# A change to a kernel

A Trainium2 kernel in raw Bass. Each change is traced through the code before it is run; then its result is given, and at the end why.

## The inputs

From the reference program:

~~~python
kernel_name = 'mk_adaln_ffn_d2_seqx_r4_a8d78d'
~~~

The reference program's inputs, by name, type and shape:

~~~text
x: float32 [8, 512, 256]
itok_B_0_3: int32 [8]
itok_B_0_8: int32 [8]
L0_cond_lora_A: float32 [4, 16, 256]
L0_cond_lora_B: float32 [4, 256, 16]
L0_cond_lang_embed: float32 [4, 256]
L0_ffn_clip_x: float32 [1]
L0_ffn_clip_down: float32 [1]
L0_ffn_w_gate: float32 [704, 256]
L0_ffn_w_up: float32 [704, 256]
L0_ffn_w_down: float32 [256, 704]
L1_cond_W1: float32 [10, 256, 64]
L1_cond_b1: float32 [10, 64]
L1_cond_W2: float32 [10, 64, 256]
L1_cond_b2: float32 [10, 256]
L1_cond_gamma: float32 [10, 256]
L1_cond_beta: float32 [10, 256]
L1_ffn_Wr: float32 [256, 9]
L1_ffn_Wg: float32 [9, 256, 704]
L1_ffn_Wu: float32 [9, 256, 704]
L1_ffn_Wd: float32 [9, 704, 256]
~~~

## The kernel

This version passes the check below. Parts that the changes do not touch are left out, as marked.

~~~python
from contextlib import ExitStack
import concourse.bass as bass
from concourse import mybir
P = 128
T = 4096
H = 256
I = 704
NB = 8
E = 9
REG = T + P
TILES = T * 2 // P + E - 1
DUMMY = E * REG
ROWS = DUMMY + P
PAY = 260
EW = 4 * I + 6 * H
MAGIC = 12582912.0
ALU = mybir.AluOpType
ACT = mybir.ActivationFunctionType
F32 = mybir.dt.float32
BF16 = mybir.dt.bfloat16
I32 = mybir.dt.int32
F16 = mybir.dt.float16
AX = mybir.AxisListType.X
AXY = mybir.AxisListType.XY
RMAX = bass.bass_isa.ReduceOp.max
CW = [P] * 5 + [I - 5 * P]
PW = [2 * I, 2 * I, 6 * H]
EXPO = 0x7F800000
SLOT = 6 * H
class Queues:
    def __init__(self, nc, ctx):
        self.nc, self.ctx = nc, ctx
        self.lists = {k: [] for k in ("pe", "act", "dve", "pool", "sp")}
        self.sems, self.count = {}, {}
        self.seen = {k: {} for k in self.lists}
    def wait(self, eng, marks):
        for name, value in marks:
            if self.seen[eng].get(name, 0) < value:
                self.seen[eng][name] = value
                s = self.sems[name]
                self.lists[eng].append(lambda e, s=s, v=value: e.wait_ge(s, v))
    def put(self, eng, name, waits, build, by=1):
        self.wait(eng, [w for w in waits if w is not None])
        if name is None:
            self.lists[eng].append(build)
            return None
        if name not in self.sems:
            self.sems[name] = self.ctx.enter_context(self.nc.semaphore("s_" + name))
            self.count[name] = 0
        self.count[name] += by
        s = self.sems[name]
        self.lists[eng].append(lambda e: build(e).then_inc(s, by))
        return (name, self.count[name])
    def dma(self, eng, name, waits, build):
        return self.put(eng, name, waits, build, 16)
def build_program(nc, x, xT, id0, id1, loraA, loraB, emb, clips, wg, wu, wd, W1, b1, W2, b2, gam, bet,
                  Wr, Wg, Wu, Wd, out):
    ctx = ExitStack()
    with ctx:
        q = Queues(nc, ctx)
        put, dma = q.put, q.dma
        Ws = nc.dram_tensor("halves", (E, P, EW), F32, kind="Internal").ap()
        Xs = nc.dram_tensor("rows", (ROWS, PAY), F32, kind="Internal").ap()
        big = ctx.enter_context(nc.sbuf_tensor("big", [P, E * EW], F32))
        small = ctx.enter_context(nc.sbuf_tensor("small", [P, 14000], F32))
        ps = ctx.enter_context(nc.psum_tensor("ps", [P, 8, 512], F32))
# ... lines 67 to 69 left out
        def carve(base, at, shape, dt=F32):
            n = 1
            for s in shape:
                n *= s
            words = n if dt not in (BF16, F16) else (n + 1) // 2
            v = base[:, at[0]:at[0] + words]
            at[0] += words
            if dt != F32:
                v = v.bitcast(dt)
            if dt in (BF16, F16):
                v = v[:, 0:n]
            if len(shape) == 2:
                v = v.rearrange("p (a b) -> p a b", a=shape[0])
            if len(shape) == 3:
                v = v.rearrange("p (a b c) -> p a b c", a=shape[0], b=shape[1])
            return v
        a = [0]
        ident = carve(small, a, [P])
        onesf = carve(small, a, [P])
        identb = carve(small, a, [P], BF16)
        tri = carve(small, a, [P], BF16)
        onesb = carve(small, a, [P], BF16)
        D4 = carve(small, a, [4, E])
        RB = carve(small, a, [E])
        base = carve(small, a, [E])
        mhalf = carve(small, a, [2])
        pcol = carve(small, a, [1])
        io72 = carve(small, a, [TILES])
        offI = carve(small, a, [TILES], I32)
        rowI = carve(small, a, [TILES], I32)
        rowF = carve(small, a, [TILES])
        slotF = carve(small, a, [TILES])
        ids = carve(small, a, [16], I32)
        cl = carve(small, a, [2])
        sig = carve(small, a, [2])
        sc = carve(small, a, [16])
        swg = carve(small, a, [3, 6])
        rwg = carve(small, a, [3, 6])
        cs = carve(small, a, [2, 6])
        mx = carve(small, a, [NB])
        hmx = carve(small, a, [NB])
        SD = carve(small, a, [H])
        wdT = carve(small, a, [6, H], BF16)
# ... lines 113 to 121 left out
        AT = carve(small, a, [NB, 32])
        BT = carve(small, a, [NB, H])
        embS = carve(small, a, [NB, 2])
        tT = carve(small, a, [2, 512])
        xq = carve(small, a, [2, 1024], BF16)
# ... lines 127 to 130 left out
        dg = carve(small, a, [P])
        assert a[0] <= 14000, a
        a = [common]
        W1S = carve(small, a, [3, P])
# ... lines 135 to 139 left out
        hq = carve(big, a7, [2, 6, 256], BF16)
        x1 = carve(big, a7, [3, 512])
# ... lines 142 to 161 left out
        pk = carve(small, a, [8])
        OH = carve(small, a, [2, 36], BF16)
# ... lines 164 to 166 left out
        GE = carve(small, a, [TILES, E])
        GA = carve(small, a, [TILES, E])
# ... lines 169 to 171 left out
        U = [carve(small, a, [TILES]) for _ in range(3)]
# ... lines 173 to 195 left out
        k0 = put("pool", "const", [], lambda e: e.memset(ident, 0.0))
# ... lines 197 to 200 left out
        k0 = put("pool", "const", [], lambda e: e.memset(padT, 0.0))
# ... lines 202 to 215 left out
        k0 = put("pool", "const", [k0], lambda e: e.iota(padT[:, 259:260].bitcast(I32), [[0, 1]], base=T,
                 channel_multiplier=1))
# ... lines 218 to 221 left out
        kedge = put("dve", "edge", [], lambda e: e.memset(stu[64:128, 5, :], 1.0))
        pieces = [(e_, j) for e_ in (4, 5, 6, 7, 8, 0, 1, 2, 3) for j in range(3)]
        EARLY = 12
        hl, stored = {}, {}
        def slot_in(n):
            o = n * SLOT if n < EARLY else 8 * 3072 + ((n - EARLY) % 3) * SLOT
            return bigf[:, o:o + PW[pieces[n][1]]]
        def col(v, n):
            c = 3 * pieces[n][0] + pieces[n][1]
            return v[:, c:c + 1]
        def halves_out(n):
# ... lines 233 to 240 left out
            return hi.bitcast(F16), lo.bitcast(F16)
        def half_load(n, waits):
            e_, j = pieces[n]
            v, nm = slot_in(n), f"hl{n if n < EARLY else n % 6}"
            if j < 2:
                hl["in", n] = dma("sp", nm, waits, lambda e: e.dma_start(v, (Wg, Wu)[j][e_]))
            else:
                v3 = v.rearrange("p (c n) -> p c n", c=6)
                dma("sp", nm, waits, lambda e: e.dma_start(v3[:, 0:5, :], Wd[e_, 0:640].rearrange("(c p) n -> p c n", p=P)))
                for r in range(2):
                    hl["in", n] = dma("sp", nm, [], lambda e, r=r: e.dma_start(v3[64 * r:64 * r + 64, 5, :], Wd[e_, 640:704]))
        def half_sum(n, waits, dve=False):
            v = slot_in(n)
            w = PW[pieces[n][1]]
# ... lines 255 to 259 left out
            else:
                m = put("act", "hsum", [hl["in", n], hl.get(("junk",)), *waits], lambda e: e.activation(
                    junk, v, ACT.Abs, accum_out=col(wsum, n)))
                hl["junk",] = m
            m = put("pool", "htop", [m], lambda e: e.partition_all_reduce(col(wtop, n), col(wsum, n), P, RMAX))
            hl["top", n] = m
        def pow2(name, waits, top, un, scl):
            m = put("dve", name, waits, lambda e: e.tensor_scalar(un.bitcast(I32), top.bitcast(I32), EXPO, None, ALU.bitwise_and))
            m = put("dve", name, [m], lambda e: e.tensor_scalar(un, un, 2.0 ** -100, 2.0 ** -14, ALU.max, ALU.mult))
            return put("dve", name, [m], lambda e: e.reciprocal(scl, un))
        def half_scale(n):
            hl["sc", n] = pow2("hsc", [hl["top", n]], col(wtop, n), col(wun, n), col(wsc, n))
        def half_hi(n, waits=()):
            hl["hi", n] = put("act", "hhi", [hl["sc", n], stored.get(n - 4), *waits], lambda e: e.activation(
                halves_out(n)[0], slot_in(n), ACT.Copy, scale=col(wsc, n)))
        def half_lo(n):
            e_, j = pieces[n]
            w = PW[j]
            hi, lo = halves_out(n)
            hl["lo", n] = m = put("dve", "hlo", [hl["hi", n]], lambda e: e.scalar_tensor_tensor(
                lo, slot_in(n), col(wsc, n), hi, ALU.mult, ALU.subtract))
            if j == 2:
                hl["lo", n] = m = put("dve", "hlo", [m], lambda e: e.tensor_copy(lo[64:128, 5 * H:6 * H], hi[64:128, 5 * H:6 * H]))
            if n >= EARLY:
                return
            o = (EARLY + n % 4) * SLOT
            ov = bigf[:, o:o + w].rearrange("p (a n) -> p a n", a=2)
            dv = Ws[e_].rearrange("p (a n) -> p a n", a=2)[:, :, j * I:j * I + w // 2]
            stored[n] = dma("sp", f"hst{n % 4}", [m], lambda e: e.dma_start(dv, ov))
        dma("sp", "ids", [], lambda e: e.dma_start(ids[0:1, 0:8], id0))
        lid = dma("sp", "ids", [], lambda e: e.dma_start(ids[0:1, 8:16], id1))
        def load_w(name, dst, src):
            dma("sp", name, [], lambda e: e.dma_start(dst[:, 0:5, :], src[0:640].rearrange("(c p) h -> p c h", p=P)))
            return dma("sp", name, [], lambda e: e.dma_start(dst[0:64, 5, :], src[640:704]))
# ... lines 294 to 296 left out
        def load_x(b, waits):
            lx.append(dma("sp", f"xin{b % 2}", waits, lambda e: e.dma_start(
                xin[:, b % 2], xT[:, :, 512 * b:512 * b + 512].rearrange("c p n -> p c n"))))
        lora = []
        def load_lora(b):
            def three(e):
                v = e.value_load(ids[0:1, b:b + 1], min_val=0, max_val=3)
                s = q.sems[f"lora{b}"]
                e.dma_start(AT[:, b:b + 1, :], loraA[bass.ds(v, 1)].rearrange("a p k -> p a k")).then_inc(s, 16)
                e.dma_start(BT[0:16, b:b + 1, :], loraB[bass.ds(v, 1)].rearrange("a r d -> r a d")).then_inc(s, 16)
                return e.dma_start(embS[:, b:b + 1, :], emb[bass.ds(v, 1)].rearrange("a p k -> p a k"))
            q.sems[f"lora{b}"] = ctx.enter_context(nc.semaphore(f"s_lora{b}"))
# ... lines 309 to 349 left out
        ev = {}
        turned = {}
        kq = {}
        def quant(j):
            st, landed = ((stg, lg), (stu, lu), (std, ld))[j]
            kq[j] = quant_w(j, st, (6, 6, 2)[j], qd if j == 2 else qg, landed, turned.get(j - 1))
# ... lines 356 to 388 left out
        kmx = expand(0)
        stages = [[], [], []]
        order = iter(range(EARLY))
        kd = None
        for i in range(2, NB + 1):
            stages = [[n for _, n in zip(range(1 if i == 2 else 2), order)], stages[0], stages[1]]
            summed, scaled, split = stages
            if i < NB:
                project(i)
            for n in (2 * i - 2, 2 * i - 1):
                if n < EARLY:
                    half_load(n, [])
            for n in scaled:
                half_scale(n)
            for n in split:
                half_lo(n)
            if i == 3:
                quant(2)
            for n in scaled[0:1]:
                half_hi(n)
            kmx = expand(i - 1)
            for n in scaled[1:]:
                half_hi(n)
            for k, n in enumerate(summed):
                half_sum(n, [kq[1]], k == 1)
            if i <= 3:
                turn(i - 1)
            if i == NB:
                lwr = dma("sp", "wr", [], lambda e: e.dma_start(WrS, Wr))
                lpad = dma("sp", "pad", [k0], lambda e: e.dma_start(out[T:T + P, :], padT[:, 0:H]))
                lpad = dma("sp", "pad", [k0], lambda e: e.dma_start(Xs[DUMMY:DUMMY + P, :], padT))
        ev = ev[2]
        for k in range(2):
            kd = put("dve", "dg", [kq[2], kid, kd], lambda e, k=k: e.tensor_scalar(dg, ident, swg[:, 2, k:k + 1], None, ALU.mult))
            kd = put("pe", "dgp", [kd, ev], lambda e, k=k: e.matmul(ps[:, 6, P * k:P * k + P], onesf, dg, start=True, stop=True))
        ksd = put("dve", "dg", [kd], lambda e: e.tensor_copy(SD, ps[:, 6, 0:H]))
        ksig = put("act", "sig", [lcl], lambda e: e.activation(sig, cl, ACT.Sigmoid))
        def scale(col, parts, mark, n):
            m = put("dve", "sc", [mark], lambda e: e.tensor_reduce(sc[:, col:col + 1], parts, AX, ALU.max))
            m = put("pool", "par", [m], lambda e: e.partition_all_reduce(sc[:, col + 1:col + 2], sc[:, col:col + 1], P, RMAX))
            m = put("dve", "sc", [m, ksig], lambda e: e.tensor_scalar(sc[:, col:col + 1], sc[:, col + 1:col + 2],
                                                                    sig[:, n:n + 1], 1.0 / 127.0, ALU.mult, ALU.mult))
            return put("dve", "sc", [m], lambda e: e.reciprocal(sc[:, col + 1:col + 2], sc[:, col:col + 1]))
        kx = scale(0, mx, kmx, 0)
        for j in range(2):
            kcs = put("dve", "cs", [kx], lambda e, j=j: e.tensor_scalar(cs[:, j, :], swg[:, j, :], sc[:, 0:1], None, ALU.mult))
        S = 16
        first_done = [pc[NB - 1], tdone[NB - 1], cdone[NB - 1]]
        tk = {}
        def mk(kind, s):
            return tk[kind, s] if s >= 0 else None
        def load_l1(b):
            def params(e):
                v = e.value_load(ids[0:1, 8 + b:9 + b], min_val=0, max_val=9)
                r, s_ = b % 3, q.sems[f"par{b % 3}"]
                e.dma_start(W1S[:, r:r + 1, :], W1[bass.ds(v, 1)].rearrange("a p k -> p a k")).then_inc(s_, 16)
                e.dma_start(b1S[0:64, r:r + 1, :], b1[bass.ds(v, 1)].rearrange("a p k -> p a k")).then_inc(s_, 16)
                e.dma_start(W2S[0:64, r:r + 1, :], W2[bass.ds(v, 1)].rearrange("a p k -> p a k")).then_inc(s_, 16)
                e.dma_start(W2S[64:65, r, :], b2[bass.ds(v, 1)]).then_inc(s_, 16)
                e.dma_start(gS[:, r, :], gam[bass.ds(v, 1)].partition_broadcast(P)).then_inc(s_, 16)
                return e.dma_start(bS[:, r, :], bet[bass.ds(v, 1)].partition_broadcast(P))
            name = f"par{b % 3}"
            if name not in q.sems:
                q.sems[name] = ctx.enter_context(nc.semaphore("s_" + name))
                q.count[name] = 0
            q.count[name] += 80
            tk["par", b] = dma("sp", name, [*(first_done if b < 3 else []), mk("beta", 2 * b - 5)], params)
        def load_xk(s):
            tk["xk", s] = dma("sp", f"xk{s % 2}", [*(first_done if s < 2 else []), mk("x1", s - 2)], lambda e: e.dma_start(
                xk[:, s % 2, :].rearrange("p (t n) -> p t n", t=2),
                x[256 * s:256 * s + 256, :].rearrange("(t p) n -> p t n", p=P)))
# ... lines 460 to 462 left out
        for s in range(2):
            load_xk(s)
        xqd, gu_use = {}, {}
        sil, prod, freeu = {}, {}, {}
        def quant_x(b):
            m = put("act", "xm", [kx, cdone[b]], lambda e: e.activation(cT[:, b, :], cT[:, b, :], ACT.Copy, bias=MAGIC,
                                                                       scale=sc[:, 1:2]))
            m = put("dve", "xq", [m, gu_use.get(b - 2)], lambda e: e.tensor_scalar(
                xq[:, b % 2, :], cT[:, b, :], MAGIC + 127.0, MAGIC, ALU.min, ALU.subtract))
            xqd[b] = put("dve", "xq", [m], lambda e: e.tensor_scalar(xq[:, b % 2, :], xq[:, b % 2, :], -128.0, None,
                                                                     ALU.max))
        quant_x(0)
        for n in stages[0]:
            half_scale(n)
        for n in stages[1]:
            half_lo(n)
        for n in stages[0]:
            half_hi(n)
        for n in stages[0]:
            half_lo(n)
        halved = [[hl["lo", 2 * b], hl["lo", 2 * b + 1]] if b < 6 else [stored[2 * b - 4], stored[2 * b - 3]] for b in range(NB)]
        n = 0
        for b in range(NB):
            for c in range(6):
                w, s = P, n % 4
                first = [kz, cdone[NB - 1], ev, ksd, tdone[NB - 1], xqd[b]]
                for j, wT in enumerate((wgT, wuT)):
                    for k in range(2):
                        m = put("pe", "gu", [*first, (sil if j == 0 else freeu).get(n - 4)],
                                lambda e, j=j, k=k, wT=wT, w=w, s=s, b=b, c=c: e.matmul(
                                    ps[0:w, 4 * j + s, :], wT[:, k, P * c:P * c + w],
                                    xq[:, b % 2, 512 * k:512 * k + 512], start=(k == 0), stop=(k == 1)))
                gu_use[b] = m
                sil[n] = put("act", "sil", [m, kcs, prod.get(n - 4)], lambda e, w=w, s=s, c=c: e.activation(
                    sgb[0:w, s, :], ps[0:w, s, :], ACT.Silu, scale=cs[0:w, 0, c:c + 1]))
                if c in (0, 2, 4):
                    freeu[n] = k = put("act", "ub", [m, kcs, prod.get(n - 4)], lambda e, s=s, c=c, n_=n // 2: e.activation(
                        ub[:, n_ % 2, :], ps[:, 4 + s, :], ACT.Copy, scale=cs[:, 1, c:c + 1]))
                    prod[n] = put("pool", "prodp", [k, sil[n], *halved[b]], lambda e, s=s, c=c, b=b, n_=n // 2: e.tensor_tensor(
                        hB[:, b, c, :], ub[:, n_ % 2, :], sgb[:, s, :], ALU.mult))
                    pooled = prod[n]
                else:
                    freeu[n] = prod[n] = put("dve", "prod", [sil[n], m, kedge, *halved[b]], lambda e, w=w, s=s, c=c, b=b: e.scalar_tensor_tensor(
                        hB[0:w, b, c, :], ps[0:w, 4 + s, :], cs[0:w, 1, c:c + 1], sgb[0:w, s, :], ALU.mult, ALU.mult))
                n += 1
                if c == 1 and b + 1 < NB:
                    quant_x(b + 1)
            khm = put("dve", "hmx", [prod[n - 1], pooled], lambda e, b=b: e.tensor_reduce(hmx[:, b:b + 1], hB[:, b], AXY, ALU.max,
                                                                                 apply_absolute_value=True))
        kh = scale(2, hmx, khm, 1)
        ksd = put("dve", "dg", [kh, ksd], lambda e: e.tensor_scalar(SD, SD, sc[:, 2:3], None, ALU.mult))
        l0 = [kh, gu_use[NB - 1], sil[n - 1]]
        wload = []
        def load_expert(e_, a, z, waits):
            at_ = pieces.index((e_, 0))
            wload.append(dma("sp", f"ew{len(wload)}", [*waits, *(stored[at_ + j] for j in range(3))],
                             lambda e: e.dma_start(bigf[:, e_ * EW + a:e_ * EW + z], Ws[e_][:, a:z])))
        def zone_free(n):
            e_, j = pieces[n]
            return None if e_ == 8 else mk("hq", 2 * ((e_ * EW + EW // 2 + j * I + PW[j] // 2 - 1) // 3072) + 1)
        def st_hy(s):
            v = hB[:, s // 2, :, 256 * (s % 2):256 * (s % 2) + 256]
            tk["hy", s] = put("act", "hy", [kh], lambda e: e.activation(v, v, ACT.Copy, bias=MAGIC, scale=sc[:, 3:4]))
        def st_hq(s):
            v = hB[:, s // 2, :, 256 * (s % 2):256 * (s % 2) + 256]
            m = put("dve", "hq", [mk("hy", s), mk("pd", s - 2), *l0], lambda e: e.tensor_scalar(
                hq[:, s % 2], v, MAGIC + 127.0, MAGIC, ALU.min, ALU.subtract))
            tk["hq", s] = put("dve", "hq", [m], lambda e: e.tensor_scalar(
                hq[:, s % 2], hq[:, s % 2], -128.0, None, ALU.max))
        def st_down(s):
            for t in range(2):
                for c in range(6):
                    w = CW[c]
                    tk["pd", s] = put("pe", "pd", [*l0, mk("hq", s), mk("x1", s - 2)], lambda e, t=t, c=c, w=w: e.matmul(
                        ps[:, s % 2, 256 * t:256 * t + 256], hq[0:w, s % 2, c, P * t:P * t + P], wdT[0:w, c, :],
                        start=(c == 0), stop=(c == 5)))
        def st_x1(s):
            v = x1[:, s % 3, :]
            m = put("dve", "x1", [mk("pd", s), ksd, mk("y", s - 3), mk("xst", s - 3)], lambda e: e.tensor_tensor(
                v.rearrange("p (t n) -> p t n", t=2), ps[:, s % 2, :].rearrange("p (t n) -> p t n", t=2),
                SD.rearrange("p (a n) -> p a n", a=1).to_broadcast([P, 2, H]), ALU.mult))
            tk["x1", s] = put("dve", "x1", [m, mk("xk", s)], lambda e: e.tensor_tensor(v, v, xk[:, s % 2, :], ALU.add))
        def st_xst(s):
            v = x1[:, s % 3, :]
            tk["xst", s] = dma("sp", f"xst{s % 3}", [tk["x1", s]], lambda e: e.dma_start(
                out[256 * s:256 * s + 256, :].rearrange("(t p) n -> p t n", p=P), v.rearrange("p (t n) -> p t n", t=2)))
        def st_px(s):
            for t in range(2):
                for k in range(2):
                    m = put("pe", "px", [tk["x1", s], mk("x1T", s - 1)], lambda e, t=t, k=k: e.transpose(
                        ps[:, 2, 256 * k + P * t:256 * k + P * t + P], x1[:, s % 3, 256 * t + P * k:256 * t + P * k + P], ident))
            tk["px", s] = m
        def st_x1T(s):
            tk["x1T", s] = put("act", "x1T", [mk("px", s), mk("hd", s - 2)], lambda e: e.activation(x1T[:, s % 2, :], ps[:, 2, :], ACT.Copy))
        def st_hd(s):
            b = s // 2
            for k in range(2):
                tk["hd", s] = put("pe", "hd", [mk("x1T", s), mk("par", b), mk("relu", s - 1)], lambda e, k=k: e.matmul(
                    ps[0:64, 3, 0:256], W1S[:, b % 3, 64 * k:64 * k + 64], x1T[:, s % 2, 256 * k:256 * k + 256],
                    start=(k == 0), stop=(k == 1)))
        def st_relu(s):
            b = s // 2
            tk["relu", s] = put("act", "relu", [tk["hd", s], mk("par", b), mk("ad", s - 2)], lambda e: e.activation(
                hT1[0:64, s % 2, :], ps[0:64, 3, 0:256], ACT.Relu, bias=b1S[0:64, b % 3, :]))
        def st_ad(s):
            b = s // 2
            for t in range(2):
                tk["ad", s] = put("pe", "ad", [tk["relu", s], kone, mk("par", b), mk("y", s - 1)], lambda e, t=t: e.matmul(
                    ps[:, 4, 256 * t:256 * t + 256], hT1[0:65, s % 2, P * t:P * t + P], W2S[0:65, b % 3, :],
                    start=True, stop=True))
        def st_ln(s):
            r = s % 2
            tk["y", s] = put("dve", "y", [tk["ad", s], mk("gam", s - 2)], lambda e: e.tensor_tensor(
                yb[:, r, :], ps[:, 4, :], x1[:, s % 3, :], ALU.add))
            for t in range(2):
                m = put("dve", "bn", [tk["y", s]], lambda e, t=t: e.bn_stats(st6[:, r, t, :], yb[:, r, 256 * t:256 * t + 256]))
# ... lines 579 to 581 left out
            m = put("dve", "bn", [], lambda e: e.tensor_scalar(vpe[:, r, :], mv[:, r, :, 1], 1e-5, None, ALU.add))
            m = put("pool", "rstd", [m, mk("nrm", s - 2)], lambda e: e.tensor_tensor(
                rstd[:, r, :], vpe[:, r, :], mhalf, ALU.pow))
            tk["rstd", s] = put("pool", "rstd", [m], lambda e: e.tensor_tensor(
                nb[:, r, :], nm[:, r, :], rstd[:, r, :], ALU.mult))
        def st_nrm(s):
            r = s % 2
            for t in range(2):
                tk["nrm", s] = put("act", "nrm", [mk("rstd", s)], lambda e, t=t: e.activation(
                    yb[:, r, 256 * t:256 * t + 256], yb[:, r, 256 * t:256 * t + 256], ACT.Identity,
                    bias=nb[:, r, t:t + 1], scale=rstd[:, r, t:t + 1]))
        def st_aff(s):
            b, r = s // 2, s % 2
            pv = pay[b % 3][:, 2 * r:2 * r + 2, :]
            y3 = yb[:, r, :].rearrange("p (t n) -> p t n", t=2)
            g3 = gS[:, b % 3:b % 3 + 1, :].to_broadcast([P, 2, H])
            b3 = bS[:, b % 3:b % 3 + 1, :].to_broadcast([P, 2, H])
            tk["gam", s] = m = put("pool", "gam", [tk["nrm", s], mk("par", b), mk("sc", b - 3)], lambda e: e.tensor_tensor(
                pv[:, :, 0:H], y3, g3, ALU.mult))
            put("pool", "gam", [], lambda e: e.iota(pv[:, :, 259:260].bitcast(I32), [[P, 2], [0, 1]], base=256 * s,
                                                    channel_multiplier=1))
            tk["beta", s] = put("pool", "gam", [m], lambda e: e.tensor_tensor(pv[:, :, 0:H], pv[:, :, 0:H], b3, ALU.add))
        def st_pl(s):
            b, r = s // 2, s % 2
            pv = pay[b % 3][:, 2 * r:2 * r + 2, :]
            for t in range(2):
                for k in range(2):
                    m = put("pe", "pl", [tk["beta", s], mk("lnT", s - 1)], lambda e, t=t, k=k: e.transpose(
                        ps[:, 5, 256 * k + P * t:256 * k + P * t + P], pv[:, t, P * k:P * k + P], ident))
            tk["pl", s] = m
        def st_lnT(s):
            tk["lnT", s] = put("act", "lnT", [mk("pl", s), mk("lg", s - 2)], lambda e: e.activation(lnT[:, s % 2, :], ps[:, 5, :], ACT.Copy))
        def st_logit(s):
            b, r = s // 2, s % 2
            for t in range(2):
                o = 16 * (2 * r + t)
                for k in range(2):
                    tk["lg", s] = put("pe", "lg", [tk["lnT", s], lwr, mk("L", b - 1)], lambda e, t=t, k=k, o=o: e.matmul(
                        ps[:, 6, o:o + E], lnT[:, r, 256 * k + P * t:256 * k + P * t + P], WrS[:, k, :],
                        start=(k == 0), stop=(k == 1)))
        def bc(v):
            return v.rearrange("p (t a) -> p t a", a=1).to_broadcast([P, 4, E])
        def tt(name, waits, o, i0, i1, op):
            return put("dve", name, waits, lambda e: e.tensor_tensor(o, i0, i1, op))
        def red(name, waits, o, i0, op):
            return put("dve", name, waits, lambda e: e.tensor_reduce(o, i0, AX, op))
        oh1, oh2 = [ohF[:, 36 * k:36 * k + 36].rearrange("p (t n) -> p t n", t=4) for k in range(2)]
        dl, ex = [v[:, 0:36].rearrange("p (t n) -> p t n", t=4) for v in (dlF, exF)]
        posIf = [v.rearrange("p k t -> p (k t)") for v in posI]
        def st_L(b):
            lv = ps[:, 6, 0:64].rearrange("p (t n) -> p t n", t=4)[:, :, 0:E]
            tk["L", b] = put("dve", "rt", [tk["lg", 2 * b + 1], mk("route", b - 1), mk("ex", b - 1)], lambda e:
                             e.tensor_copy(Lg, lv))
        def st_route(b):
            m = tk["L", b]
            m = mm = red("rt", [m], m1, Lg, ALU.max)
            tt("rt", [m], dl, Lg, bc(m1), ALU.subtract)
            m = tt("rt", [], Eq, Lg, bc(m1), ALU.is_equal)
            m = tt("rt", [m], Eq, Eq, D4, ALU.mult)
            m = red("rt", [m], k1, Eq, ALU.max)
            m = tt("rt", [m], oh1, D4, bc(k1), ALU.is_equal)
            m = put("dve", "rt", [m], lambda e: e.scalar_tensor_tensor(L2, oh1, -3.0e38, Lg, ALU.mult, ALU.add))
            m = red("rt", [m], m2, L2, ALU.max)
            md = tt("rt", [m], dlF[:, 36:40], m2, m1, ALU.subtract)
            tk["ex", b] = put("act", "ex", [md], lambda e: e.activation(exF, dlF, ACT.Exp))
            m = tt("rt", [m], Eq, L2, bc(m2), ALU.is_equal)
            m = tt("rt", [m], Eq, Eq, D4, ALU.mult)
            m = red("rt", [m], k2, Eq, ALU.max)
            mo2 = tt("rt", [m], oh2, D4, bc(k2), ALU.is_equal)
            o3 = OH[:, b % 2, :].rearrange("p (t n) -> p t n", t=4)
            tk["oh", b] = tt("rt", [mo2, mk("rk", b - 2)], o3, oh1, oh2, ALU.add)
        def st_rank(b):
            oh = OH[:, b % 2, :]
            for t in range(5):
                o = 9 * t if t < 4 else 64
                for u in range(min(t + 1, 4)):
                    tk["rk", b] = put("pe", "rk", [tk["oh", b], mk("pos", b - 1)], lambda e, t=t, u=u, o=o: e.matmul(
                        ps[:, 7, o:o + 9], tri if u == t else onesb, oh[:, 9 * u:9 * u + 9],
                        start=(u == 0), stop=(u == min(t, 3))))
        def st_route2(b):
            pv = pay[b % 3]
            mb = tt("rt", [tk["rk", b], k0, mk("route", b - 1)], pos, ps[:, 7, 0:36].rearrange("p (t n) -> p t n", t=4),
                    base.rearrange("p (a n) -> p a n", a=1).to_broadcast([P, 4, E]), ALU.add)
            tk["pos", b] = tt("rt", [mb], base, ps[:, 7, 64:73], base, ALU.add)
            mz = red("rt", [tk["ex", b]], Z, ex, ALU.add)
            m4 = tt("rt", [mb], poh.rearrange("p (k t n) -> p k t n", k=2, t=4), ohF.rearrange("p (k t n) -> p k t n", k=2, t=4),
                    pos.rearrange("p (a t) n -> p a t n", a=1).to_broadcast([P, 2, 4, E]), ALU.mult)
            mz = put("dve", "rt", [mz], lambda e: e.reciprocal(pp[:, 0:4], Z))
            m4 = red("rt", [m4], pk, poh.rearrange("p (a n) -> p a n", n=E), ALU.add)
            mz = tt("rt", [mz], pp[:, 4:8], exF[:, 36:40], pp[:, 0:4], ALU.mult)
            put("dve", "rt", [m4, mk("sc", b - 3)], lambda e: e.tensor_copy(posIf[b % 3], pk))
            mz = tt("rt", [mz], ws, pp[:, 0:4], pp[:, 4:8], ALU.add)
            put("dve", "rt", [], lambda e: e.tensor_copy(pv[:, :, 258], pk[:, 0:4]))
            mz = put("dve", "rt", [mz], lambda e: e.reciprocal(rws, ws))
            tk["route", b] = tt("rt", [mz], pv[:, :, 256:258].rearrange("p t k -> p k t"),
                                pp.rearrange("p (k t) -> p k t", k=2),
                                rws.rearrange("p (a t) -> p a t", a=1).to_broadcast([P, 2, 4]), ALU.mult)
        def st_scatter(b, half):
            for t in range(2 * half, 2 * half + 2):
                for k in range(2):
                    tk["sc", b] = dma("pool", f"sc{b % 3}", [tk["route", b], tk["beta", 2 * b + 1]], lambda e, t=t, k=k:
                        e.indirect_dma_start(out=Xs[:, :], out_offset=bass.IndirectOffsetOnAxis(
                            ap=posI[b % 3][:, k, t:t + 1], axis=0), in_=pay[b % 3][:, t, :], in_offset=None))
        for i in range(S + 8):
            def at(lag, f):
                if 0 <= i - lag < S:
                    f(i - lag)
            def piece(lag, f, *more):
                if 0 <= i - lag < 27 - EARLY:
                    f(EARLY + i - lag, *more)
            rb, odd = divmod(i - 6, 2)
            sb, half = divmod(i - 8, 2)
            at(4, st_aff)
            at(1, st_hq)
            at(2, st_x1)
            if not odd and 0 <= rb < NB:
                st_L(rb)
            at(3, st_ln)
            piece(1, half_sum, [])
            at(0, st_hy)
            at(1, st_down)
            at(2, st_px)
            at(2, st_x1T)
            at(2, st_hd)
            at(4, st_pl)
            at(2, st_relu)
            at(4, st_lnT)
            piece(3, half_lo)
            piece(2, half_scale)
            at(3, st_nrm)
            if 0 <= i - 2 < 27 - EARLY:
                half_hi(EARLY + i - 2, [zone_free(EARLY + i - 2)])
            at(2, st_ad)
            at(4, st_logit)
            if 0 <= rb < NB:
                (st_route2 if odd else st_route)(rb)
                if not odd:
                    st_rank(rb)
            if 0 <= sb < NB - 1:
                st_scatter(sb, half)
            if odd and rb == NB - 1:
                st_scatter(rb, 0)
                st_scatter(rb, 1)
            if 2 <= i < S:
                load_xk(i)
            at(2, st_xst)
            piece(0, half_load, [hl.get(("hi", EARLY + i - 3)), hl.get(("lo", EARLY + i - 3)), *l0, ev, xqd[NB - 1]])
            if i == S - 1:
                load_expert(4, 0, 4096, [mk("hq", 13)])
            if i == S:
                load_expert(4, 4096, EW, [mk("hq", S - 1)])
            if i == S + 1:
                load_expert(5, 0, EW, [mk("hq", S - 1), hl["lo", 26]])
            if i == S + 2:
                load_expert(6, 0, EW, [hl["lo", 26]])
            if i == S + 3:
                load_expert(7, 0, EW, [tk["y", S - 1], tk["xst", S - 1], tk["pd", S - 1], tk["x1", S - 1]])
            b = (i - 5) // 2 + 3
            if i >= 5 and i % 2 == 1 and 3 <= b < NB:
                load_l1(b)
        last = NB - 1
        cond_done = [tk["route", last], tk["lg", S - 1], tk["rk", last], tk["ex", last], tk["lnT", S - 1],
                     tk["beta", S - 1], tk["ad", S - 1]]
        cnt, nt, cum, A9, one9, tmp = tt9
        e72, r72, _ = t72
        m = tt("tb", cond_done, cnt, base, RB, ALU.subtract)
        mI = put("dve", "tb", [], lambda e: e.tensor_copy(baseI, base))
        m1_ = put("dve", "tb", [], lambda e: e.memset(one9, 1.0))
        m = put("dve", "tb", [m], lambda e: e.tensor_scalar(tmp, cnt, 1.0 / 128, 127.0 / 256, ALU.mult, ALU.add))
        m = put("dve", "tb", [m], lambda e: e.tensor_scalar(nt, tmp, MAGIC, MAGIC, ALU.add, ALU.subtract))
        ma = put("dve", "tb", [m], lambda e: e.tensor_scalar(A9, nt, -128.0, float(REG), ALU.mult, ALU.add))
        m = put("dve", "tb", [m, m1_], lambda e: e.tensor_tensor_scan(cum, one9, nt, 0.0, ALU.mult, ALU.add))
        c72 = cum.rearrange("p (a n) -> p a n", a=1).to_broadcast([P, TILES, E])
# ... lines 755 to 757 left out
        mr = tt("tb", [m], GA, GE, a72, ALU.mult)
        me = red("tb", [m], e72, GE, ALU.add)
        mr = red("tb", [mr], r72, GA, ALU.add)
        me = put("dve", "tb", [me], lambda e: e.tensor_scalar(e72, e72, float(E - 1), float(2 * EW), ALU.min, ALU.mult))
        me = put("dve", "tb", [me], lambda e: e.tensor_copy(offI, e72))
        mr = put("dve", "tb", [mr], lambda e: e.scalar_tensor_tensor(r72, io72, 128.0, r72, ALU.mult, ALU.add))
        mr = put("dve", "tb", [mr], lambda e: e.tensor_scalar(rowF, r72, float(DUMMY), None, ALU.min))
        ms = put("dve", "tb", [mr], lambda e: e.tensor_scalar(slotF, rowF, pcol, None, ALU.add))
        tab = put("dve", "tb", [mr], lambda e: e.tensor_copy(rowI, rowF))
        for e_ in range(E):
            def padded(e, e_=e_):
                v = e.value_load(baseI[0:1, e_:e_ + 1], min_val=0, max_val=DUMMY - P)
                return e.dma_start(Xs[bass.ds(v, P), :], padT)
            lpad = dma("sp", "pad", [mI], padded)
        mg = me
        put("dve", "tu", [me], lambda e: e.tensor_scalar(GA[:, :, 0:1], GE[:, :, 0:1], -1.0, 1.0, ALU.mult, ALU.add))
        mg = tt("tu", [], GA[:, :, 1:E], GE[:, :, 0:E - 1], GE[:, :, 1:E], ALU.subtract)
        mg = put("dve", "tu", [mg], lambda e: e.tensor_copy(GA[:, :, E - 1], GE[:, :, E - 2]))
        w3 = wun.rearrange("p (n j) -> p j n", j=3)
        for j in range(3):
            mg = tt("tu", [mg], GE, GA, w3[:, j:j + 1, :].to_broadcast([P, TILES, E]), ALU.mult)
            mg = red("tu", [mg], U[j], GE, ALU.add)
        rows_ready = [lpad, tk["sc", last], tk["sc", last - 1], tk["sc", last - 2]]
        out_ready = [lpad] + [mk("xst", s) for s in range(S - 3, S)]
        kidh = put("dve", "identh", rows_ready, lambda e: e.tensor_copy(identh, ident))
        def load_rows(t):
            def rows(e):
                v = e.value_load(rowI[0:1, t:t + 1], min_val=0, max_val=DUMMY)
                return e.dma_start(xs[t % 9], Xs[bass.ds(v, P), :])
            tk["xs", t] = dma("sp", f"xs{t % 9}", [tab, *rows_ready, mk("add", t - 9)], rows)
        def x_bound(t):
            tk["xa", t] = put("act", "xa", [mk("xs", t), mk("xp", t - 3), mk("xc", t - 6)], lambda e: e.activation(
                xh[t % 3][:, 0, :], xs[t % 9][:, 0:H], ACT.Abs, accum_out=xc[t % 6][:, 0:1]))
        def x_scale(t):
            c = xc[t % 6]
            tk["xsc", t] = pow2("xsc", [mk("xa", t), mk("sg", t - 6), mk("hid", t - 6)], c[:, 0:1], c[:, 1:2], c[:, 2:3])
            put("dve", "xc", [tk["xsc", t], mg], lambda e: e.tensor_scalar(c[:, 3:4], c[:, 1:2], U[0][:, t:t + 1], None, ALU.mult))
            tk["xc", t] = put("dve", "xc", [], lambda e: e.tensor_scalar(c[:, 4:5], c[:, 1:2], U[1][:, t:t + 1], None, ALU.mult))
        def x_hi(t):
            tk["xhi", t] = put("act", "xhi", [mk("xsc", t)], lambda e: e.activation(
                xh[t % 3][:, 0, :], xs[t % 9][:, 0:H], ACT.Copy, scale=xc[t % 6][:, 2:3]))
        def x_lo(t):
            tk["xlo", t] = put("dve", "xlo", [mk("xhi", t), mk("xp", t - 3)], lambda e: e.scalar_tensor_tensor(
                xh[t % 3][:, 1, :], xs[t % 9][:, 0:H], xc[t % 6][:, 2:3], xh[t % 3][:, 0, :], ALU.mult, ALU.subtract))
        psx = ps[:, 6, :].bitcast(F16)
        psh = psf[:, 2048:3072].bitcast(F16)
        def turn_rows(t):
            for k in range(4):
                tk["xp", t] = put("pe", "xp", [mk("xlo", t), mk("xhi", t), kidh, mk("xsT", t - 1)], lambda e, k=k: e.transpose(
                    psx[:, P * k:P * k + P], xh[t % 3][:, k // 2, P * (k % 2):P * (k % 2) + P], identh))
        def evac_rows(t):
            tk["xsT", t] = put("dve", "xsT", [mk("xp", t), mk("up", t - 2)], lambda e: e.tensor_copy(
                xsT[t % 2], psx[:, 0:4 * P].rearrange("p (k n) -> p k n", k=4)))
        off = {}
        def proj(t, j, free):
            def first(e):
                off[t] = e.value_load(offI[0:1, t:t + 1], min_val=0, max_val=(E - 1) * 2 * EW)
            if j == 0:
                put("pe", None, [tab], first)
            for h in range(2):
                for n, (k, xp, wp) in enumerate([(k, *c) for k in range(2) for c in ((0, 0), (0, 1), (1, 0))]):
                    m = put("pe", ("gate", "up")[j], [tk["xsT", t], free, *wload, hl["hi", 26], hl["lo", 26]], lambda e, h=h, k=k, xp=xp, wp=wp, n=n: e.matmul(
                        ps[:, 2 * j + h, 0:352], xsT[t % 2][:, 2 * xp + k, :],
                        bigh[:, bass.ds(off[t] + wp * EW + (2 * j + k) * I + 352 * h, 352)], start=(n == 0), stop=(n == 5)))
            tk[("gate", "up")[j], t] = m
        def silu(t):
            tk["sg", t] = put("act", "sg", [tk["gate", t], mk("xc", t), mk("hid", t - 2)], lambda e: e.activation(
                sgE[t % 2].rearrange("p (a n) -> p a n", a=2), ps[:, 0:2, 0:352], ACT.Silu, scale=xc[t % 6][:, 3:4]))
        def times(t):
            tk["hid", t] = put("dve", "hid", [mk("sg", t), mk("up", t), mk("hhi", t - 2), mk("hlo", t - 2)],
                               lambda e: e.scalar_tensor_tensor(
                hid[t % 2].rearrange("p (a n) -> p a n", a=2), ps[:, 2:4, 0:352], xc[t % 6][:, 4:5],
                sgE[t % 2].rearrange("p (a n) -> p a n", a=2), ALU.mult, ALU.mult))
        def h_bound(t):
            tk["ha", t] = put("act", "ha", [mk("hid", t), mk("hp", t - 2), mk("yw", t - 4)], lambda e: e.activation(
                hh[t % 2][:, 0:I], hid[t % 2], ACT.Abs, accum_out=hc[t % 4][:, 0:1]))
        def h_scale(t):
            c = hc[t % 4]
            tk["hsc2", t] = pow2("hsc2", [mk("ha", t), mk("yw", t - 4)], c[:, 0:1], c[:, 1:2], c[:, 2:3])
        def h_hi(t):
            tk["hhi", t] = put("act", "hhi2", [mk("hsc2", t)], lambda e: e.activation(
                hh[t % 2][:, 0:I], hid[t % 2], ACT.Copy, scale=hc[t % 4][:, 2:3]))
        def h_lo(t):
            for o, a_, b_ in ((I, 5 * P, I), (6 * P, 0, 5 * P)):
                tk["hlo", t] = put("dve", "hlo2", [mk("hhi", t), mk("hp", t - 2)], lambda e, o=o, a_=a_, b_=b_: e.scalar_tensor_tensor(
                    hh[t % 2][:, o:o + b_ - a_], hid[t % 2][:, a_:b_], hc[t % 4][:, 2:3], hh[t % 2][:, a_:b_],
                    ALU.mult, ALU.subtract))
        def turn_hid(t):
            for c in range(11):
                tk["hp", t] = put("pe", "hp", [mk("hhi", t), mk("hlo", t), mk("hTa", t - 1), mk("hTb", t - 1)], lambda e, c=c: e.transpose(
                    psh[:, P * c:P * c + P], hh[t % 2][:, P * c:P * c + P], identh))
        def evac_hid_a(t):
            tk["hTa", t] = put("act", "hTa", [mk("hp", t), mk("dn", t - 2), mg], lambda e: e.activation(
                hTE[t % 2][:, 0:8, :], psh[:, 0:1024].rearrange("p (c n) -> p c n", c=8), ACT.Copy))
        def evac_hid_b(t):
            tk["hTb", t] = put("dve", "hTb", [mk("hp", t), mk("dn", t - 2), mg], lambda e: e.tensor_copy(
                hTE[t % 2][:, 8:11, :], psh[:, 1024:1408].rearrange("p (c n) -> p c n", c=3)))
        def down(t):
            terms = [(P, 5, 1, 5)] + [(P, *x) for c in range(5) for x in ((c, 0, c), (c, 1, c), (6 + c, 0, c))] + [(64, 5, 0, 5)]
            for n, (w, hc_, wp, c) in enumerate(terms):
                tk["dn", t] = put("pe", "dn", [mk("hTa", t), mk("hTb", t), mk("yw", t - 1)], lambda e, n=n, w=w, hc_=hc_, wp=wp, c=c: e.matmul(
                    ps[:, 7, 0:H], hTE[t % 2][0:w, hc_, :], bigh[0:w, bass.ds(off[t] + wp * EW + 4 * I + H * c, H)],
                    start=(n == 0), stop=(n == len(terms) - 1)))
# ... lines 861 to 868 left out
        def finish(t):
            tk["yw", t] = put("dve", "yw", [mk("w", t), tk["dn", t], mk("add", t - 3)], lambda e: e.tensor_scalar(
                yw[t % 3], ps[:, 7, 0:H], wt[t % 4][:, 2:3], U[2][:, t:t + 1], ALU.mult, ALU.mult))
            tk["add", t] = dma("pool", "add", [tk["yw", t], mk("add", t - 1), *out_ready], lambda e: e.indirect_dma_start(
                out=out[:, :], out_offset=bass.IndirectOffsetOnAxis(ap=xs[t % 9][:, 259:260].bitcast(I32), axis=0),
                in_=yw[t % 3], in_offset=None, compute_op=ALU.add))
# ... lines 875 to 884 left out
        for t in range(TILES + 2):
            def on(lag, f):
                if 0 <= t - lag < TILES:
                    f(t - lag)
# ... lines 889 to 908 left out
            on(-5, load_rows)
        q.wait("sp", [tk["add", TILES - 1], *out_ready])
        block = ctx.enter_context(nc.Block())
        @block.sync
        def _(e):
            for f in q.lists["sp"]:
                f(e)
        @block.tensor
        def _(e):
            for f in q.lists["pe"]:
                f(e)
        @block.scalar
        def _(e):
            for f in q.lists["act"]:
                f(e)
        @block.vector
        def _(e):
            for f in q.lists["dve"]:
                f(e)
        @block.gpsimd
        def _(e):
            for f in q.lists["pool"]:
                f(e)
def kernel(x, itok_B_0_3, itok_B_0_8, L0_cond_lora_A, L0_cond_lora_B, L0_cond_lang_embed, L0_ffn_clip_x,
# ... lines 933 to 938 left out
    def split(a, k):
        a = np.asarray(a)
        lead, n = a.shape[:-2], a.shape[-1]
        a = a.reshape(*lead, k, 128, n)
        return np.ascontiguousarray(np.swapaxes(a, -3, -2)).reshape(*lead, 128, k * n)
# ... lines 944 to 970 left out
    for name, a in ins.items():
        a = np.ascontiguousarray(a)
        arrays["in_" + name] = a
        aps[name] = nc.dram_tensor("in_" + name, a.shape, mb.dt.from_np(a.dtype), kind="ExternalInput").ap()
    out = nc.dram_tensor("out_0", (4096 + 128, 256), mb.dt.float32, kind="ExternalOutput").ap()
# ... lines 976 to 980 left out
~~~

## The check

Each version is built for the chip and then run in the instruction-level simulator with its race detector on. The run must end, and the outputs must be finite and agree with the reference within bounds. A version can fail by a data race, a semaphore race, a deadlock, NaN or inf, wrong values, a read of memory that it has not written, or a refusal by the build. The simulator fills memory that was never written with NaN and refuses most reads of bytes that still belong to an earlier tile.

## Change 1, to the kernel above

~~~diff
--- before.py
+++ after.py
@@ -94,6 +94,7 @@
         base = carve(small, a, [E])
         mhalf = carve(small, a, [2])
         pcol = carve(small, a, [1])
+        first_silu = carve(small, a, [2])
         io72 = carve(small, a, [TILES])
         offI = carve(small, a, [TILES], I32)
         rowI = carve(small, a, [TILES], I32)
@@ -423,6 +424,7 @@
             kd = put("pe", "dgp", [kd, ev], lambda e, k=k: e.matmul(ps[:, 6, P * k:P * k + P], onesf, dg, start=True, stop=True))
         ksd = put("dve", "dg", [kd], lambda e: e.tensor_copy(SD, ps[:, 6, 0:H]))
         ksig = put("act", "sig", [lcl], lambda e: e.activation(sig, cl, ACT.Sigmoid))
+        put("act", "table", [k0], lambda e: e.activation(first_silu[:, 0:1], pcol, ACT.Silu))
         def scale(col, parts, mark, n):
             m = put("dve", "sc", [mark], lambda e: e.tensor_reduce(sc[:, col:col + 1], parts, AX, ALU.max))
             m = put("pool", "par", [m], lambda e: e.partition_all_reduce(sc[:, col + 1:col + 2], sc[:, col:col + 1], P, RMAX))
@@ -437,6 +439,8 @@
         tk = {}
         def mk(kind, s):
             return tk[kind, s] if s >= 0 else None
+        def scattered_rows(b):
+            return [tk["sc", b, t] for t in range(4)] if b >= 0 else []
         def load_l1(b):
             def params(e):
                 v = e.value_load(ids[0:1, 8 + b:9 + b], min_val=0, max_val=9)
@@ -476,11 +480,8 @@
             half_scale(n)
         for n in stages[1]:
             half_lo(n)
-        for n in stages[0]:
-            half_hi(n)
-        for n in stages[0]:
-            half_lo(n)
-        halved = [[hl["lo", 2 * b], hl["lo", 2 * b + 1]] if b < 6 else [stored[2 * b - 4], stored[2 * b - 3]] for b in range(NB)]
+        def halved(b):
+            return [hl["lo", 2 * b], hl["lo", 2 * b + 1]] if b < 6 else [stored[2 * b - 4], stored[2 * b - 3]]
         n = 0
         for b in range(NB):
             for c in range(6):
@@ -498,15 +499,22 @@
                 if c in (0, 2, 4):
                     freeu[n] = k = put("act", "ub", [m, kcs, prod.get(n - 4)], lambda e, s=s, c=c, n_=n // 2: e.activation(
                         ub[:, n_ % 2, :], ps[:, 4 + s, :], ACT.Copy, scale=cs[:, 1, c:c + 1]))
-                    prod[n] = put("pool", "prodp", [k, sil[n], *halved[b]], lambda e, s=s, c=c, b=b, n_=n // 2: e.tensor_tensor(
+                    prod[n] = put("pool", "prodp", [k, sil[n], *halved(b)], lambda e, s=s, c=c, b=b, n_=n // 2: e.tensor_tensor(
                         hB[:, b, c, :], ub[:, n_ % 2, :], sgb[:, s, :], ALU.mult))
                     pooled = prod[n]
                 else:
-                    freeu[n] = prod[n] = put("dve", "prod", [sil[n], m, kedge, *halved[b]], lambda e, w=w, s=s, c=c, b=b: e.scalar_tensor_tensor(
+                    freeu[n] = prod[n] = put("dve", "prod", [sil[n], m, kedge, *halved(b)], lambda e, w=w, s=s, c=c, b=b: e.scalar_tensor_tensor(
                         hB[0:w, b, c, :], ps[0:w, 4 + s, :], cs[0:w, 1, c:c + 1], sgb[0:w, s, :], ALU.mult, ALU.mult))
                 n += 1
                 if c == 1 and b + 1 < NB:
                     quant_x(b + 1)
+                    if b + 1 >= 5:
+                        half_load(EARLY + b - 4, [xqd[b + 1]])
+                if b == 0 and c == 3:
+                    for k in stages[0]:
+                        half_hi(k)
+                    for k in stages[0]:
+                        half_lo(k)
             khm = put("dve", "hmx", [prod[n - 1], pooled], lambda e, b=b: e.tensor_reduce(hmx[:, b:b + 1], hB[:, b], AXY, ALU.max,
                                                                                  apply_absolute_value=True))
         kh = scale(2, hmx, khm, 1)
@@ -596,7 +604,7 @@
             y3 = yb[:, r, :].rearrange("p (t n) -> p t n", t=2)
             g3 = gS[:, b % 3:b % 3 + 1, :].to_broadcast([P, 2, H])
             b3 = bS[:, b % 3:b % 3 + 1, :].to_broadcast([P, 2, H])
-            tk["gam", s] = m = put("pool", "gam", [tk["nrm", s], mk("par", b), mk("sc", b - 3)], lambda e: e.tensor_tensor(
+            tk["gam", s] = m = put("pool", "gam", [tk["nrm", s], mk("par", b), *scattered_rows(b - 3)], lambda e: e.tensor_tensor(
                 pv[:, :, 0:H], y3, g3, ALU.mult))
             put("pool", "gam", [], lambda e: e.iota(pv[:, :, 259:260].bitcast(I32), [[P, 2], [0, 1]], base=256 * s,
                                                     channel_multiplier=1))
@@ -669,7 +677,7 @@
             mz = put("dve", "rt", [mz], lambda e: e.reciprocal(pp[:, 0:4], Z))
             m4 = red("rt", [m4], pk, poh.rearrange("p (a n) -> p a n", n=E), ALU.add)
             mz = tt("rt", [mz], pp[:, 4:8], exF[:, 36:40], pp[:, 0:4], ALU.mult)
-            put("dve", "rt", [m4, mk("sc", b - 3)], lambda e: e.tensor_copy(posIf[b % 3], pk))
+            put("dve", "rt", [m4, *scattered_rows(b - 3)], lambda e: e.tensor_copy(posIf[b % 3], pk))
             mz = tt("rt", [mz], ws, pp[:, 0:4], pp[:, 4:8], ALU.add)
             put("dve", "rt", [], lambda e: e.tensor_copy(pv[:, :, 258], pk[:, 0:4]))
             mz = put("dve", "rt", [mz], lambda e: e.reciprocal(rws, ws))
@@ -679,9 +687,12 @@
         def st_scatter(b, half):
             for t in range(2 * half, 2 * half + 2):
                 for k in range(2):
-                    tk["sc", b] = dma("pool", f"sc{b % 3}", [tk["route", b], tk["beta", 2 * b + 1]], lambda e, t=t, k=k:
+                    tk["sc", b, t] = dma("pool", f"sc{b % 3}{t}", [tk["route", b], tk["beta", 2 * b + 1]], lambda e, t=t, k=k:
                         e.indirect_dma_start(out=Xs[:, :], out_offset=bass.IndirectOffsetOnAxis(
                             ap=posI[b % 3][:, k, t:t + 1], axis=0), in_=pay[b % 3][:, t, :], in_offset=None))
+                scattered.append(tk["sc", b, t])
+        scattered = []
+        parts = [(e_, k) for e_ in (5, 6, 7) for k in range(3)]
         for i in range(S + 8):
             def at(lag, f):
                 if 0 <= i - lag < S:
@@ -697,8 +708,8 @@
             if not odd and 0 <= rb < NB:
                 st_L(rb)
             at(3, st_ln)
-            piece(1, half_sum, [])
             at(0, st_hy)
+            piece(0, half_sum, [])
             at(1, st_down)
             at(2, st_px)
             at(2, st_x1T)
@@ -706,11 +717,11 @@
             at(4, st_pl)
             at(2, st_relu)
             at(4, st_lnT)
-            piece(3, half_lo)
-            piece(2, half_scale)
+            piece(2, half_lo)
+            piece(1, half_scale)
             at(3, st_nrm)
-            if 0 <= i - 2 < 27 - EARLY:
-                half_hi(EARLY + i - 2, [zone_free(EARLY + i - 2)])
+            if 0 <= i - 1 < 27 - EARLY:
+                half_hi(EARLY + i - 1, [zone_free(EARLY + i - 1)])
             at(2, st_ad)
             at(4, st_logit)
             if 0 <= rb < NB:
@@ -725,23 +736,30 @@
             if 2 <= i < S:
                 load_xk(i)
             at(2, st_xst)
-            piece(0, half_load, [hl.get(("hi", EARLY + i - 3)), hl.get(("lo", EARLY + i - 3)), *l0, ev, xqd[NB - 1]])
-            if i == S - 1:
-                load_expert(4, 0, 4096, [mk("hq", 13)])
+            if EARLY + i + 1 >= EARLY + 3 and EARLY + i + 1 < 27:
+                half_load(EARLY + i + 1, [hl["hi", EARLY + i - 2], hl["lo", EARLY + i - 2]])
+            if i == 12:
+                load_expert(4, 0, 1024, [mk("hq", 11)])
+            if i == 14:
+                load_expert(4, 1024, 4096, [mk("hq", 13)])
             if i == S:
                 load_expert(4, 4096, EW, [mk("hq", S - 1)])
-            if i == S + 1:
-                load_expert(5, 0, EW, [mk("hq", S - 1), hl["lo", 26]])
-            if i == S + 2:
-                load_expert(6, 0, EW, [hl["lo", 26]])
-            if i == S + 3:
-                load_expert(7, 0, EW, [tk["y", S - 1], tk["xst", S - 1], tk["pd", S - 1], tk["x1", S - 1]])
+            while i > S and scattered and parts:
+                e_, k = parts[0]
+                if e_ == 7 and i < S + 3:
+                    break
+                parts.pop(0)
+                load_expert(e_, 1536 * k, min(1536 * k + 1536, EW), [scattered.pop(0), mk("hq", S - 1), hl["lo", 26],
+                            *([tk["y", S - 1], tk["xst", S - 1], tk["pd", S - 1], tk["x1", S - 1]] if e_ == 7 else [])])
+            scattered.clear()
             b = (i - 5) // 2 + 3
             if i >= 5 and i % 2 == 1 and 3 <= b < NB:
                 load_l1(b)
         last = NB - 1
+        assert not parts
         cond_done = [tk["route", last], tk["lg", S - 1], tk["rk", last], tk["ex", last], tk["lnT", S - 1],
                      tk["beta", S - 1], tk["ad", S - 1]]
+        put("act", "table", cond_done, lambda e: e.activation(first_silu[:, 1:2], pcol, ACT.Silu))
         cnt, nt, cum, A9, one9, tmp = tt9
         e72, r72, _ = t72
         m = tt("tb", cond_done, cnt, base, RB, ALU.subtract)
@@ -764,11 +782,12 @@
         mr = put("dve", "tb", [mr], lambda e: e.tensor_scalar(rowF, r72, float(DUMMY), None, ALU.min))
         ms = put("dve", "tb", [mr], lambda e: e.tensor_scalar(slotF, rowF, pcol, None, ALU.add))
         tab = put("dve", "tb", [mr], lambda e: e.tensor_copy(rowI, rowF))
+        lpads = [lpad]
         for e_ in range(E):
             def padded(e, e_=e_):
                 v = e.value_load(baseI[0:1, e_:e_ + 1], min_val=0, max_val=DUMMY - P)
                 return e.dma_start(Xs[bass.ds(v, P), :], padT)
-            lpad = dma("sp", "pad", [mI], padded)
+            lpads.append(dma(("sp", "act")[e_ % 2], f"pad{e_ % 2}", [mI], padded))
         mg = me
         put("dve", "tu", [me], lambda e: e.tensor_scalar(GA[:, :, 0:1], GE[:, :, 0:1], -1.0, 1.0, ALU.mult, ALU.add))
         mg = tt("tu", [], GA[:, :, 1:E], GE[:, :, 0:E - 1], GE[:, :, 1:E], ALU.subtract)
@@ -777,8 +796,8 @@
         for j in range(3):
             mg = tt("tu", [mg], GE, GA, w3[:, j:j + 1, :].to_broadcast([P, TILES, E]), ALU.mult)
             mg = red("tu", [mg], U[j], GE, ALU.add)
-        rows_ready = [lpad, tk["sc", last], tk["sc", last - 1], tk["sc", last - 2]]
-        out_ready = [lpad] + [mk("xst", s) for s in range(S - 3, S)]
+        rows_ready = [*lpads, *scattered_rows(last), *scattered_rows(last - 1), *scattered_rows(last - 2)]
+        out_ready = [*lpads] + [mk("xst", s) for s in range(S - 3, S)]
         kidh = put("dve", "identh", rows_ready, lambda e: e.tensor_copy(identh, ident))
         def load_rows(t):
             def rows(e):
~~~

### Trace

1. Hunks in order.
- `first_silu = carve(small, a, [2])`: two words in `small`; later offsets move 8 bytes.
- ACT Silu into `first_silu[:, 0:1]` from `pcol`, waits `k0`, semaphore "table".
- `scattered_rows(b)`: four marks `tk["sc", b, t]`.
- `half_hi`/`half_lo` of `stages[0]` move from before the gate/up loop to b=0, c=3; `halved` becomes a function.
- `half_load(12..14)` moves into that loop at b=4,5,6 with wait `xqd[b + 1]`.
- `gam` and the `posI` copy wait four marks instead of one.
- The scatter gets semaphores `sc{b%3}{t}`; lists `scattered` and `parts` are new.
- `half_sum`, `half_scale`, `half_hi` and `half_lo` run one trip earlier; `half_sum` now follows `st_hy`.
- `half_load(13+i)` for i=2..13; expert loads are split.
- A second Silu; pads alternate SP/ACT on pad0/pad1; `rows_ready` and `out_ready` take lists.

2. Space and the Silu. The growth is 8 bytes per partition; the left-out carves prevent a total. Both outputs are written by ACT alone and never read. `pcol` is read under `k0`, but the write of `pcol` sits among left-out lines, so that order stays unverified in print. If `pcol` holds partition numbers, Silu is finite. SBUF in and out is legal for ScalarE.

3. Does `halved(b)` find its keys after the move? Stages by trip: i=2 [0]; i=3 [1,2]; i=4 [3,4]; i=5 [5,6]; i=6 [7,8]; i=7 [9,10]; i=8 [11]. So `stages[0]`=[11] and `stages[1]`=[9,10]. At b=0 the keys are lo 0 and 1, present. At b=5 they are lo 10 and 11; 11 is created at b=0, c=3. At b=7 they are `stored[10]` and `stored[11]`, present.
Could this cycle? ACT's hi(11) follows sil[3] and waits sc(11), earlier on DVE, and `stored[7]`, earlier on SP. DVE's lo(11) follows prod[3], which needs sil[3]. No later instruction feeds either.

4. Early loads 12..14. Slots start at 8*3072=24576: load 12 covers 24576..25983, 13 covers 26112..27519, 14 covers 27648..29183. `hB` takes eight zones of 3072 words, judging by `zone_free`. What lies at 24576 is a left-out carve. The old wait on `xqd[NB - 1]` points to `cT`, 1024 words per b. With `cT` at 24576 the three slots touch `cT[0]`..`cT[4]` (28672..29695), and `xqd[5]` comes after every read of those, since DVE's "xq" marks count in order.
Among the old waits removed: kh, gu_use[7], sil[47], ev. `xqd[5]` waits `gu_use[3]`, whose matmuls waited `kz, cdone[NB - 1], ev, ksd`. So ev is still covered; the others matter only for later writes, taken next.

5. hi(12) writes expert 8's area, 34816 and up, with `zone_free` returning None. Formerly l0 reached it through the load. Can it now overwrite `sgb`, `ub` or the weights while they are in use? On ACT at i=0, `at(0, st_hy)` precedes `piece(0, half_sum, [])`, and `st_hy` waits kh. kh follows khm, which waits prod[47] and `pooled`. All products are finished then, and prod[47] waited the last matmul. hi(12) at i=1 is behind that wait on the same queue, and lo(12) waits hi(12). The hunk's reordering keeps this order. `junk` is written by these same ACT sums after kh too.

6. Load/use order in the main loop. i=2: load 15 waits hi 12 (emitted i=1) and lo 12 (i=2); its slot is 0, shared with 12. i=3: `half_sum(15)` finds `hl["in", 15]`. i=7: load 20 waits 17 (hi i=6, lo i=7). i=13: load 26 waits 23 (lo i=13). Every load is emitted the trip before its sum.
Semaphores hl0..hl5: n=12 reuses hl0 after n=0, whose consumers precede xqd[5] on DVE; 18 reuses it after load 15 waited hi(12). No wait can be met by another load's increments.

7. `zone_free` one trip earlier. n=15 at i=4: 2879//3072=0, hq 1 (i=2). n=16 at i=5: 3583 gives zone 1, hq 3 (i=4). n=18 at i=7: 7231 gives 2, hq 5 (i=6). n=21 at i=10: 11583 gives 3, hq 7. n=23 at i=12: 13055 gives 4, hq 9. n=24 at i=13: 15935 gives 5, hq 11 (i=12). n=26 at i=15: 17407 gives 5. All keys exist and were issued earlier.
ACT to SP cycle? `half_sum(12+i)` needs SP's tail of trip i-1, whose waits are x1(i-3), beta(i-5) at most, hi(9+i) and lo(9+i), and at i=13 those of expert 4's first load; each was queued before trip i. No cycle.

8. Expert loads. Expert 4 starts at 17408: words 0..1023 end at 18431, zone 5, hq 11 at i=12. Words 1024..4095 end at 21503, zone 6, hq 13 at i=14. The rest is in zone 7, hq 15 at i=16. Correct.
Parts by trip: i=17 scatter(4,1) yields two: (5,0),(5,1). i=18: (5,2),(6,0). i=19: (6,1),(6,2). i=20: (7,0),(7,1). i=21 has six marks: (7,2). `assert not parts` holds. `lo 26` is emitted at i=16, y 15 at i=18. Ranges 0..1536, 3072, 4352 cover EW.
Could expert 6 (26112..30463) hit `hq` or `x1`? SP emits xst(15) at i=17 before these loads and waits x1(15), hence pd(15). Expert 7 carries y, xst, pd and x1 itself. Waiting on scatters adds no cycle: scatters need parameter loads ending at i=13 and xk at i=15, earlier on SP.

9. Scatter marks. sc(b') halves are emitted at i=8+2b' and 9+2b'; `gam` for b'+3 first comes at i=10+2b', the `posI` copy at 13+2b'. Keys exist. Each (b,t) adds 32; b=7 reaches sc1t only after the copy waited b=4's marks, so SP's wait for 64 cannot be met early. The last three blocks' marks cover all twelve semaphores by cumulative counts.

10. Pads. Experts 0,2,..8 go on SP with pad0, 1,3,5,7 on ACT with pad1, each waiting mI. Destinations start at base_e in regions of REG=T+P rows, so they are disjoint from each other and from scattered rows below base_e. `lpads` holds the earlier pad mark and all nine; consumers wait all. The Trainium skill's DMA page puts plain copies on either SP or ACT. `value_load` is already used on two engines, SP and PE. ACT's preceding Silu waits `cond_done`, none of which depends on the pads.

11. Semaphore count: 9 more for scatters, 1 table, 2 pads, 7 more ew, about 19. The architecture page of the Trainium skill gives the 256 on the core, of which some are reserved; visible names come short of that.

12. Weighing. No fault follows from the printed lines. The riskiest access is load 12..14 into the `cT` area, closed by `xqd[b + 1]` if `cT` starts at 24576; next is hi(12) into expert 8, closed by `st_hy`'s wait on kh. The remaining doubt is in unseen carves and `pcol`'s mark; a fault there would be a data race. The forecast is a pass.

Verdict before the run: it passes the check (chance of passing: 80 in 100).

### Result

The version failed with a semaphore race.

~~~text
SemaphoreRace: SP (I-728) waits for semaphore $218 s_pad0 >= 16, which can be met by SP (I-662) (incremented it to 16) and also by SP (I-718) (incremented it to 80): on hardware the wait may pass after either.
~~~

## Trying a fix

SP's wait for s_pad0 >= 16 (I-728) can pass after I-662, which takes the count to 16, or after I-718, which takes it to 80. The change's `lpads.append(...)` keeps every pad mark. Experts 0, 2, 4, 6, 8 give pad0 16, 32, 48, 64, 80; experts 1, 3, 5, 7 give pad1 16 to 64. `rows_ready` lists them ascending, so `wait` emits each value. All five pad0 DMAs share only the wait on mI and are issued before it. The fifth increment is ordered after neither the wait for 16 nor the first increment. pad1 has the same fault, and so does `out_ready`. A repair must wait only for each semaphore's full total. Trimming `lpads` once, before both lists, serves every consumer and keeps both queues.

~~~diff
--- before.py
+++ after.py
@@ -797,4 +797,5 @@
             mg = tt("tu", [mg], GE, GA, w3[:, j:j + 1, :].to_broadcast([P, TILES, E]), ALU.mult)
             mg = red("tu", [mg], U[j], GE, ALU.add)
+        lpads = [lpads[0], *lpads[-2:]]
         rows_ready = [*lpads, *scattered_rows(last), *scattered_rows(last - 1), *scattered_rows(last - 2)]
         out_ready = [*lpads] + [mk("xst", s) for s in range(S - 3, S)]
~~~

The trimmed list holds the earlier pad mark, pad1 at 64 and pad0 at 80. Each value is its semaphore's final total, so no uncounted increment remains and all nine transfers are still awaited. Scatter marks are taken only after both k transfers, so they lack this slip. No space or semaphore is added, and ACT's pads do not depend on later SP work. The remaining risk is a data race behind left-out carves that this stop hid. Chance of passing: 85 in 100.

The patched version passed the check.

The run confirms that totals alone satisfy the check; the patched version was not run on a chip. The patch gives up no overlap: the failing version also waited for the same totals before each consumer, so only redundant partial waits go, and the patch only quiets the check. "A repair must wait only for each semaphore's full total" is too strong: had the stores on each semaphore been chained, each waiting for the one before, the partial waits would be safe as well.

## Why change 1 failed

An increment that a wait did not count is safe when it is ordered after the wait, or after the increments that the wait counted. The message applies this rule, and the Trainium skill's DMA page agrees that a partial count does not show which of several DMAs has landed. The passing kernel kept only the last mark of `pad`, 176, over eleven stores. Only the checker objects; a chip would not be harmed.

The trace in hindsight. Step 10 went wrong. It rested on "`lpads` holds the earlier pad mark and all nine; consumers wait all", which is true of the totals but does not make the partial waits safe. It checked destinations and queues but never wrote out semaphore values. The printed `self.count[name] += by`, the test `self.seen[eng].get(name, 0) < value` and the lone `[mI]` were enough to do so before the run.

Step 6 had asked the right question for the `hl` semaphores, and step 9 for the scatter semaphores; `pad0` and `pad1` got no such question. Step 12 then said that no fault followed from the printed lines, and placed the remaining doubt in carves and `pcol` as a data race. The first statement was wrong, and the patched version's pass bears out no such data race. The recount of the zones in step 7, of the parts in step 8 and of the 19 semaphores in step 11 holds.

To carry over. When a change keeps a list of DMA marks where one final mark stood, write out each wait value per semaphore and check that every increment which a wait does not count is ordered after that wait or after the increments it counts. Waiting for the total as well protects the data but does not clear the partial wait.
